# A change to a kernel

A Trainium2 kernel in raw Bass. Each change is traced through the code before it is run; then its result is given, and at the end why.

## The inputs

From the reference program:

~~~python
kernel_name = 'mk_adj_resnorm_d2_adj_r2_c0cbb4'
_drawn_inputs = setup_inputs
def setup_inputs(seed: int=0):
    np.random.seed(seed)
    _w = jnp.asarray
    def _rec_inputs():
        import jax
        import jax.numpy as jnp
        _gk = jax.random.key(seed)
        x = -0.006082 + 1.001 * jax.random.normal(jax.random.fold_in(_gk, 1), (64, 128, 64), jnp.float32)
        _a = jax.random.bernoulli(jax.random.fold_in(_gk, 2), 0.125, (64, 128, 128))
        _a = jnp.logical_or(_a, jnp.swapaxes(_a, -1, -2))
        _a = jnp.logical_or(_a, jnp.eye(128, dtype=bool))
        _af = _a.astype(jnp.float32)
        _af = _af * jax.random.uniform(jax.random.fold_in(_gk, 3), (64, 128, 128), jnp.float32, 0.05, 4.42607)
        adj = _af
        return (x, adj)
    x, adj = _rec_inputs()
    def _L0_gnn_setup():
        import jax, jax.numpy as jnp
        import numpy as np
        key = jax.random.key(seed)
        ks = jax.random.split(key, 6)
        B, N, F, H, O = (2, 256, 64, 192, 64)
        x = jax.random.normal(ks[0], (B, N, F), dtype=jnp.float32)
        adj = jax.random.normal(ks[1], (B, N, N), dtype=jnp.float32)
        W1 = jax.random.normal(ks[2], (2 * F, H), dtype=jnp.float32) * (1.0 / np.sqrt(2 * F))
        b1 = jax.random.normal(ks[3], (H,), dtype=jnp.float32) * 0.02
        W2 = jax.random.normal(ks[4], (H, O), dtype=jnp.float32) * (1.0 / np.sqrt(H))
        b2 = jax.random.normal(ks[5], (O,), dtype=jnp.float32) * 0.02
        return {'x': x, 'adj': adj, 'W1': W1, 'b1': b1, 'W2': W2, 'b2': b2}
    _L0_gnn_all = _L0_gnn_setup()
    _L0_gnn_in = {k: v for k, v in _L0_gnn_all.items() if k in ('W1', 'b1', 'W2', 'b2')}
    del _L0_gnn_all
    def _L1_gnn_setup():
        import jax, jax.numpy as jnp
        import numpy as np
        B, L, C, OUT = (32, 512, 64, 64)
        BN_EPS = 1e-05
        key = jax.random.key(seed)
        kH, kA, kW = jax.random.split(key, 3)
        H = jax.random.normal(kH, (B, L, C), dtype=jnp.float32)
        A = jax.random.uniform(kA, (B, L, L), dtype=jnp.float32)
        gamma = jnp.ones((C,), jnp.float32)
        beta = jnp.zeros((C,), jnp.float32)
        W = jax.random.normal(kW, (C, OUT), dtype=jnp.float32) * 0.05
        b = jnp.zeros((OUT,), jnp.float32)
        return {'H': H, 'A': A, 'gamma': gamma, 'beta': beta, 'W': W, 'b': b}
    _L1_gnn_all = _L1_gnn_setup()
    _L1_gnn_in = {k: v for k, v in _L1_gnn_all.items() if k in ('gamma', 'beta', 'W', 'b')}
    del _L1_gnn_all
    return {'x': x, 'adj': adj, 'L0_gnn_W1': _L0_gnn_in['W1'], 'L0_gnn_b1': _L0_gnn_in['b1'], 'L0_gnn_W2': _L0_gnn_in['W2'], 'L0_gnn_b2': _L0_gnn_in['b2'], 'L1_gnn_gamma': _L1_gnn_in['gamma'], 'L1_gnn_beta': _L1_gnn_in['beta'], 'L1_gnn_W': _L1_gnn_in['W'], 'L1_gnn_b': _L1_gnn_in['b']}
def setup_inputs(seed=0):
    import zlib
    import numpy as np
    out = dict(_drawn_inputs(seed))
    spreads = {'L1_gnn_gamma': (1.0, 0.2), 'L1_gnn_beta': (0.0, 0.1), 'L1_gnn_b': (0.0, 0.1)}
    factors = {'L0_gnn_b1': 6.339, 'L0_gnn_b2': 8.0}
    for name, (base, spread) in spreads.items():
        noise = np.random.default_rng([zlib.crc32(name.encode()), seed]).standard_normal(out[name].shape)
        drawn = base * np.exp(spread * noise) if base else spread * noise
        out[name] = jnp.asarray(drawn.astype(out[name].dtype))
    for name, factor in factors.items():
        out[name] = (out[name] * factor).astype(out[name].dtype)
    return out
~~~

## The kernel

This version passes the check below. Parts that the changes do not touch are left out, as marked.

~~~python
import concourse.bass as bass
from concourse import mybir
from contextlib import ExitStack
def gnn_kernel(nc, x, adj, W1, b1, W2, b2, gamma, beta, W, bvec, out):
    f32, bf16 = mybir.dt.float32, mybir.dt.bfloat16
    ALU, ACT, AX = mybir.AluOpType, mybir.ActivationFunctionType, mybir.AxisListType
    NB, N, F = x.shape
    H = W1.shape[1]
    EPS = 1e-5
    HU = 4
    UNITS = H // HU
    SETS = 8
    C1, HQ = 3, 2
    HH = H // 2
    HALF_UNITS = UNITS // 2
    PARTS = 3
    PROWS, QROWS = PARTS, PARTS * HU
    QP0 = PROWS * SETS
    BANKS = 4
    LAG = 4
    RING = 4
    BIG = float(2 ** 60)
    PAIRS = NB // 2
    EU = UNITS // 2
    WLOADS, QSTORES = SETS, C1
    assert UNITS == SETS * C1 * HQ and N == 128 and 2 * F == 128
    ctx = ExitStack()
    with ctx:
        def sb(name, shape, dt=f32):
            return ctx.enter_context(nc.sbuf_tensor(name, shape, dt))
        def sem(name):
            return ctx.enter_context(nc.semaphore(name))
        GB = 8
        GROUPS = NB // GB
# ... lines 35 to 40 left out
        x_all = sb("x_all", [128, NB, F])
# ... lines 42 to 84 left out
        gb = sb("gb", [128, 2])
        havg = sb("havg", [128, 128])
        hdif = sb("hdif", [128, 128])
        bn_st = sb("bn_st", [128, 8, 6])
        bn_mv = sb("bn_mv", [128, 2])
# ... lines 90 to 94 left out
        ones_bf = sb("ones_bf", [PARTS, N], bf16)
        nsd_all = sb("nsd_all", [128, NB])
        l1_tiles = [t[:, :, :, :, :].rearrange("p c s q k -> p (c s q k)").rearrange(
            "p (t b f) -> p t b f", b=GB, f=F) for t in wq]
        xe, zz = ([l1_tiles[i][:, g] for g in range(GROUPS)] for i in range(2))
        g_st = [sb(f"g_st{i}", [128, GB, 6]) for i in range(2)]
        g_mv = [sb(f"g_mv{i}", [128, GB, 2]) for i in range(2)]
        g_scale = [sb(f"g_scale{i}", [128, GB]) for i in range(2)]
        g_shift = [sb(f"g_shift{i}", [128, GB]) for i in range(2)]
        d_bank = [ctx.enter_context(nc.psum_tensor(f"d_bank{i}", [128, 512], f32)) for i in range(BANKS)]
        s_bank = [ctx.enter_context(nc.psum_tensor(f"s_bank{i}", [128, 512], f32)) for i in range(2)]
        bx = ctx.enter_context(nc.psum_tensor("bx", [128, 512], f32))
        by = ctx.enter_context(nc.psum_tensor("by", [128, 512], f32))
        x_bank = [d_bank[0], d_bank[1], s_bank[0], s_bank[1]]
        a_bank = [d_bank[2], d_bank[3], bx, by]
        q_dram = [nc.dram_tensor(f"q_scratch{i}", (SETS, HU, PARTS, C1, HQ * N), f32, kind="Internal").ap()
                  for i in range(2)]
        p_dram = [nc.dram_tensor(f"p_scratch{i}", (PARTS, HH, HQ * N), f32, kind="Internal").ap()
# ... lines 113 to 122 left out
        at_psum, at_copied = sem("at_psum"), sem("at_copied")
        t_psum, t_copied, tq_split, tp_split = (sem(n) for n in ("t_psum", "t_copied", "tq_split", "tp_split"))
        pq_psum, pq_copied, q_split = sem("pq_psum"), sem("pq_copied"), sem("q_split")
        q_stored, p_stored = sem("q_stored"), sem("p_stored")
        wq_loaded, mv_loaded = sem("wq_loaded"), sem("mv_loaded")
        d_done, masks_made = sem("d_done"), sem("masks_made")
        d_for_act, d_for_dve = sem("d_for_act"), sem("d_for_dve")
        act_ind, dve_ind, contracted = sem("act_ind"), sem("dve_ind"), sem("contracted")
        s_copied, hm_step, hm_ready = sem("s_copied"), sem("hm_step"), sem("hm_ready")
        hmt_psum, hmt_copied, l0_psum, l0_added = (sem(n) for n in ("hmt_psum", "hmt_copied", "l0_psum", "l0_added"))
        ln_step, x1_ready, x1_kept = sem("ln_step"), sem("x1_ready"), sem("x1_kept")
        x1t_psum, x1t_copied = sem("x1t_psum"), sem("x1t_copied")
        t_step, q_step, pow_consts = sem("t_step"), sem("q_step"), sem("pow_consts")
        var_ready, rstd_step, rstd_ready = sem("var_ready"), sem("rstd_step"), sem("rstd_ready")
        bn_var, bn_rstd = sem("bn_var"), sem("bn_rstd")
        stats_made, bn_ready, bn_comb, wbn_ready, e_psum = sem("stats_made"), sem("bn_ready"), sem("bn_comb"), sem("wbn_ready"), sem("e_psum")
        shift_ready, e_ready = sem("shift_ready"), sem("e_ready")
        rs_ready, less_ready, at_scaled = sem("rs_ready"), sem("less_ready"), sem("at_scaled")
        nmask_made, ones_made, centred = sem("nmask_made"), sem("ones_made"), sem("centred")
        nsd_made = sem("nsd_made")
        xw_psum, xe_ready, ax_psum = sem("xw_psum"), sem("xe_ready"), sem("ax_psum")
        zz_ready, zl_ready = sem("zz_ready"), sem("zl_ready")
        y2_ready, g_mv_ready = sem("y2_ready"), sem("g_mv_ready")
        g_step, g_ready, yf_ready = sem("g_step"), sem("g_ready"), sem("yf_ready")
        out_stored = sem("out_stored")
        block = ctx.enter_context(nc.Block())
        def hi(ap):
            return ap.bitcast(bf16)
        def graphs(eng, program):
            program(0, 0, True, False)
            program(1, 1, False, False)
            with eng.Fori(1, PAIRS - 1) as pair:
                program(2 * pair, 0, False, False)
                program(2 * pair + 1, 1, False, False)
            program(NB - 2, 0, False, False, True)
            program(NB - 1, 1, False, True, True)
        @block.sync
        def _(sp):
            sp.dma_start(x_in[:, :, :], x[0:2].rearrange("b j f -> j b f")).then_inc(x_loaded, 16)
            w1_v = W1.rearrange("(t f) h -> f t h", t=2)
            sp.dma_start(w_raw[0:F], w1_v).then_inc(w1_in, 16)
            sp.dma_start(w_raw[F:128], w1_v).then_inc(w1_in, 16)
            sp.dma_start(b1_row[:, :], b1.rearrange("(a h) -> a h", a=1)).then_inc(b_in, 16)
            sp.dma_start(a_in[0][:, :], adj[0]).then_inc(a_loaded[0], 16)
            sp.dma_start(b2_row[:, :], b2.rearrange("(a h) -> a h", a=1)).then_inc(b_in, 16)
            sp.dma_start(a_in[1][:, :], adj[1]).then_inc(a_loaded[1], 16)
            sp.dma_start(w2_sb[:, :, :], W2.rearrange("(t h) o -> h t o", t=2)).then_inc(w2_in, 16)
            def value(v):
                if isinstance(v, int):
                    return v
                reg = sp.alloc_register()
                sp.reg_mov(reg, v)
                return sp.snap(reg, donate=True)
            def counts(n):
                return {"parts": value(n + 1), "wq_before": value(16 * WLOADS * (n - 1)),
                        "mv_before": value(16 * (n - 1)), "d_before": value(EU * (n - 1)),
                        "q_stored": value(16 * QSTORES * (n + 1)), "p_stored": value(16 * (n + 1))}
            def operands(cnt, par, first_use):
# ... lines 181 to 190 left out
                if first_use:
                    sp.wait_ge(wq_init[par], C1)
                    sp.wait_ge(mv_init[par], 1)
                else:
                    sp.wait_ge(d_for_dve, cnt["d_before"])
                sp.wait_ge(q_stored, cnt["q_stored"])
# ... lines 197 to 202 left out
            operands(counts(0), 0, True)
            def graph(b, par, first, last, last_pair=False):
                ahead, done, pairs_done = value(b + 2), value(b + 1), value(b // 2 + 1)
                cnt = counts(b + 1)
                if not last_pair:
                    sp.wait_ge(at_psum, done)
                    sp.wait_ge(d_done, done)
                    sp.dma_start(a_in[par][:, :], adj[bass.ds(ahead, 1)].rearrange("a j k -> (a j) k"))\
                        .then_inc(a_loaded[par], 16)
                if par == 0 and not last_pair:
                    sp.wait_ge(xt_psum, pairs_done)
                    sp.dma_start(x_in[:, :, :], x[bass.ds(ahead, 2)].rearrange("b j f -> j b f"))\
                        .then_inc(x_loaded, 16)
                if not last:
                    operands(cnt, 1 - par, first)
                if first:
                    sp.dma_start(x_all[:, :, :], x.rearrange("b j f -> j b f")).then_inc(x_all_in, 16)
                    for i in range(2):
                        rows = slice(F * i, F * i + F)
                        sp.dma_start(lw[rows], W).then_inc(l1_in, 16)
                        sp.dma_start(gb[rows, 0:1], gamma.rearrange("(c a) -> c a", a=1)).then_inc(l1_in, 16)
                        sp.dma_start(gb[rows, 1:2], beta.rearrange("(c a) -> c a", a=1)).then_inc(l1_in, 16)
                    sp.dma_start(lb_row[:, :], bvec.rearrange("(a h) -> a h", a=1)).then_inc(l1_in, 16)
            graphs(sp, graph)
            for g in range(GROUPS):
                sp.wait_ge(yf_ready, g + 1)
                sp.dma_start(out[GB * g:GB * g + GB].rearrange("b j o -> j b o"), x_all[:, GB * g:GB * g + GB])\
                    .then_inc(out_stored, 16)
            sp.wait_ge(out_stored, 16 * GROUPS)
        @block.gpsimd
        def _(pool):
            steps = [0]
            def link(ins):
                steps[0] += 1
                ins.then_inc(pool_step, 1)
                pool.wait_ge(pool_step, steps[0])
            link(nc.gpsimd.memset(ident[:, :], 0.0))
            nc.gpsimd.affine_select(out=ident[:, :], in_=ident[:, :], compare_op=ALU.not_equal, fill=1.0,
                                    base=0, pattern=[[-1, 128]], channel_multiplier=1).then_inc(ident_ready, 1)
            link(nc.gpsimd.memset(pat_w[:, :], 0.0))
            for i in range(PROWS):
                link(nc.gpsimd.affine_select(out=pat_w[:, :], in_=pat_w[:, :], compare_op=ALU.not_equal, fill=1.0,
                                             base=-SETS * i, pattern=[[-1, SETS]], channel_multiplier=1))
            rows = SETS * PARTS
            link(nc.gpsimd.memset(pat_m[:, :], 1.0))
            link(nc.gpsimd.affine_select(out=pat_m[:, :], in_=pat_m[:, :], compare_op=ALU.is_ge, fill=0.0,
                                         base=-QP0, pattern=[[-rows, HU]], channel_multiplier=1))
            nc.gpsimd.affine_select(out=pat_m[:, :], in_=pat_m[:, :], compare_op=ALU.is_ge, fill=0.0,
                                    base=QP0 + rows - 1, pattern=[[rows, HU]], channel_multiplier=-1)\
                .then_inc(pats_ready, 1)
            nc.gpsimd.memset(ones_n[:, :], 1.0).then_inc(ones_made, 1)
# ... lines 254 to 257 left out
            def split_t(n, par):
                for t in (1, 0):
                    pool.wait_ge(t_copied, 2 * n + 2 - t)
                    for i in range(1, PARTS):
                        part = tparts[par][:, i, t].rearrange("p q k -> p (q k)")
                        before = tparts[par][:, i - 1, t].rearrange("p q k -> p (q k)")
                        if i == 2:
                            pool.wait_ge(t_step, 2 * n + (1 if t else 2))
                        nc.gpsimd.tensor_tensor(part, before, hi(before)[:, 1::2], ALU.subtract)\
                            .then_inc(t_step if i == 1 else tq_split if t else tp_split, 1)
            def split_q(n, par):
                pool.wait_ge(pq_copied, n + 1)
                nc.gpsimd.tensor_tensor(pn[par][:, :], pn[par][:, :], b1_all[:, :], ALU.add).then_inc(q_step, 1)
                for i in range(1, PARTS):
                    t = qn[par]
                    if i == 2:
                        pool.wait_ge(q_step, 2 * n + 2)
                    nc.gpsimd.tensor_tensor(t[:, i], t[:, i - 1], hi(t[:, i - 1])[:, 1::2], ALU.subtract)\
                        .then_inc(q_step if i == 1 else q_split, 1)
            def degree_power(n, par):
                pool.wait_ge(d_done, n + 1)
                nc.gpsimd.tensor_tensor(rs_now[par][:, :], d_now[par][:, :], half_down[:, 0:1], ALU.pow)\
                    .then_inc(rs_ready, 1)
            def subtract_identity(n):
                pool.wait_ge(at_copied, n + 1)
                if not (isinstance(n, int) and n == 0):
                    pool.wait_ge(at_scaled, n)
                nc.gpsimd.tensor_tensor(at_less[:, :], at_raw[:, :], ident[:, :], ALU.subtract)\
                    .then_inc(less_ready, 1)
            def complement(n, par):
                pool.wait_ge(masks_made, n + 1)
                nc.gpsimd.tensor_tensor(nmask[par][:, :], ones_n[:, :], mask[par][:, :], ALU.subtract)\
                    .then_inc(nmask_made, 1)
            def finish_hm(o, par, first):
                pool.wait_ge(s_copied, 2 * o + 2)
                if not first:
                    pool.wait_ge(hmt_psum, o)
                nc.gpsimd.tensor_tensor(hm[:, :, :], pn[par][:, :].rearrange("p (t h) -> p t h", t=2),
                                        sums[par][:, :, PARTS], ALU.mult).then_inc(hm_step, 1)
                for i in range(PARTS):
                    pool.wait_ge(hm_step, PARTS * o + i + 1)
                    nc.gpsimd.tensor_tensor(hm[:, :, :], hm[:, :, :], sums[par][:, :, i], ALU.subtract)\
                        .then_inc(hm_ready if i == PARTS - 1 else hm_step, 1)
            def apply_norm(o, par):
                nc.gpsimd.tensor_tensor(x1[:, par], x1[:, par], ln_mv[:, 0:1].broadcast_to([128, F]), ALU.subtract)\
                    .then_inc(centred, 1)
                pool.wait_ge(centred, o + 1)
                pool.wait_ge(rstd_ready, o + 1)
                nc.gpsimd.tensor_tensor(x1[:, par], x1[:, par], ln_rstd[:, 0:1].broadcast_to([128, F]), ALU.mult)\
                    .then_inc(x1_ready, 1)
            def rstd(o):
                pool.wait_ge(var_ready, o + 1)
                nc.gpsimd.tensor_tensor(ln_var[:, :], ln_mv[:, 1:2], eps[:, 0:1], ALU.add).then_inc(rstd_step, 1)
                pool.wait_ge(rstd_step, o + 1)
                nc.gpsimd.tensor_tensor(ln_rstd[:, :], ln_var[:, :], half_down[:, 0:1], ALU.pow)\
                    .then_inc(rstd_ready, 1)
# ... lines 314 to 320 left out
            split_q(0, 0)
            def graph(b, par, first, last, last_pair=False):
                if not last:
                    split_t(b + 1, 1 - par)
# ... lines 325 to 337 left out
            def keep_x1(b):
                pool.wait_ge(x1_ready, b)
                pool_copy = nc.gpsimd.tensor_copy(x_all[:, bass.ds(b - 2, 2)], x1[:, :, :])
                pool_copy.then_inc(x1_kept, 1)
# ... lines 342 to 347 left out
            def add_x(g):
                pool.wait_ge(zl_ready, g + 1)
                if g == 0:
                    pool.wait_ge(x1_kept, PAIRS)
                nc.gpsimd.tensor_tensor(x_all[:, GB * g:GB * g + GB], zz[g], x_all[:, GB * g:GB * g + GB], ALU.add)\
                    .then_inc(y2_ready, 1)
            def scale_shift(g):
                i = g % 2
                pool.wait_ge(g_mv_ready, g + 1)
                if g >= 2:
                    pool.wait_ge(yf_ready, g - 1)
                nc.gpsimd.tensor_tensor(g_scale[i][:, :], g_mv[i][:, :, 1], half_down[:, 0:GB], ALU.pow)\
                    .then_inc(g_step, 1)
                pool.wait_ge(g_step, g + 1)
                nc.gpsimd.tensor_tensor(g_shift[i][:, :], g_mv[i][:, :, 0], g_scale[i][:, :], ALU.mult)\
                    .then_inc(g_ready, 1)
            for g in range(GROUPS + 1):
                if g < GROUPS:
# ... lines 366 to 369 left out
        def _(act):
            def fill_mv(i):
                nc.scalar.activation(mv[i][:, :, :, :, :].rearrange("p h c q k -> p h (c q k)"),
                                     pat_m[:, :].unsqueeze(2).broadcast_to([128, HU, C1 * HQ * N]), ACT.Copy)\
                    .then_inc(mv_init[i], 1)
            def fill_wq(i, c):
                nc.scalar.activation(wq[i][:, c].rearrange("p s q k -> p s (q k)"),
                                     pat_w[:, :].unsqueeze(2).broadcast_to([128, SETS, HQ * N]), ACT.Copy)\
                    .then_inc(wq_init[i], 1)
            def copy_xt(pair):
                act.wait_ge(xt_psum, pair + 1)
                nc.scalar.activation(xt[:, :], by[:, 0:N], ACT.Copy).then_inc(xt_copied, 1)
            def copy_t_q(n, par, first_use):
                act.wait_ge(t_psum, n + 1)
                if not first_use:
                    act.wait_ge(q_stored, 16 * QSTORES * (n - 1))
                    act.wait_ge(p_stored, 16 * (n - 1))
                nc.scalar.activation(tparts[par][:, 0, 1].rearrange("p q k -> p (q k)"),
                                     bx[0:HH, HQ * N:2 * HQ * N], ACT.Copy).then_inc(t_copied, 1)
            def copy_t_p(par):
                for q in range(HQ):
                    ins = nc.scalar.activation(tparts[par][:, 0, 0, q], bx[0:HH, N * q:N * q + N], ACT.Identity,
                                               bias=b1t_all[:, q:q + 1])
                ins.then_inc(t_copied, 1)
            def copy_at(n, first_use):
                act.wait_ge(at_psum, n + 1)
                if not first_use:
                    act.wait_ge(masks_made, n)
                    act.wait_ge(less_ready, n)
                nc.scalar.activation(at_raw[:, :], by[:, 0:N], ACT.Copy).then_inc(at_copied, 1)
            def scale_at(n, par):
                act.wait_ge(less_ready, n + 1)
                act.wait_ge(rs_ready, n + 1)
                nc.scalar.activation(at_all[:, bass.ds(n, 1)].rearrange("p a k -> p (a k)"), at_less[:, :],
                                     ACT.Identity, scale=rs_now[par][:, 0:1]).then_inc(at_scaled, 1)
            def copy_pq(n, par, first_use):
                act.wait_ge(pq_psum, n + 1)
                if not first_use:
                    act.wait_ge(contracted, UNITS * (n - 1))
                    act.wait_ge(hm_ready, n - 1)
                nc.scalar.activation(pn[par][:, :], bx[:, 0:H], ACT.Copy)
                nc.scalar.activation(qn[par][:, 0], bx[:, H:2 * H], ACT.Copy).then_inc(pq_copied, 1)
            def copy_sums(b, par, half, first_use):
                act.wait_ge(contracted, UNITS * b + HALF_UNITS * (half + 1))
                if not first_use and half == 0:
                    act.wait_ge(hm_ready, b - 1)
                nc.scalar.activation(sums[par][:, half].rearrange("p i h -> p (i h)"),
                                     s_bank[half][:, 0:(PARTS + 1) * HH], ACT.Copy).then_inc(s_copied, 1)
            def copy_hmt(o, first_use):
                act.wait_ge(hmt_psum, o + 1)
                if not first_use:
                    act.wait_ge(l0_psum, o)
                nc.scalar.activation(hm_t[:, :, :].rearrange("p t k -> p (t k)"), by[0:HH, 0:2 * N], ACT.Copy)\
                    .then_inc(hmt_copied, 1)
            def copy_x1t(pair):
                act.wait_ge(x1t_psum, pair + 1)
                nc.scalar.activation(x1t_all[:, bass.ds(pair, 1)].rearrange("p a k -> p (a k)"), by[:, 0:N], ACT.Copy)\
                    .then_inc(x1t_copied, 1)
# ... lines 428 to 439 left out
            nc.scalar.preload_act_table(ACT.Sigmoid)
            def graph(b, par, first, last, last_pair=False):
                for v in range(EU):
                    act.wait_ge(d_for_act, EU * b + v + 1)
                    if not (first and v < RING):
                        act.wait_ge(contracted, UNITS * b + 2 * (v - RING) + 1)
                    nc.scalar.activation(ind_a[v % RING][:, :], d_bank[2 * v % BANKS][:, :], ACT.Sigmoid, scale=BIG)\
                        .then_inc(act_ind, 1)
                    if v == 0 and not last:
                        copy_t_q(b + 1, 1 - par, first)
                    if v == 1 and not last:
                        copy_t_p(1 - par)
                    if v == 4 and not first:
                        copy_sums(b - 1, 1 - par, 1, True)
                    if v == 6 and not last:
                        copy_at(b + 1, False)
                    if v == 9 and first:
                        scale_at(0, 0)
                    if v == 21 and not last:
                        scale_at(b + 1, 1 - par)
                    if v == 11 and not first:
                        copy_hmt(b - 1, isinstance(b, int) and b == 1)
                    if v == 14:
                        copy_sums(b, par, 0, isinstance(b, int) and b < 2)
                    if v == 17 and not last:
                        copy_pq(b + 1, 1 - par, first)
                    if v == 19 and par == 0 and not last_pair:
                        copy_xt(b // 2 + 1)
                    if v == 23 and par == 0 and not first:
                        copy_x1t(b // 2 - 1)
            graphs(act, graph)
            copy_sums(NB - 1, 1, 1, True)
            copy_hmt(NB - 1, False)
            copy_x1t(PAIRS - 1)
            def copy_xe(g):
                act.wait_ge(xw_psum, g + 1)
                nc.scalar.activation(xe[g].rearrange("p b f -> p (b f)"), x_bank[g % 4][:, :], ACT.Copy)\
                    .then_inc(xe_ready, 1)
            def normalise(g):
                act.wait_ge(g_ready, g + 1)
                for k in range(GB):
                    y = x_all[:, GB * g + k]
                    ins = nc.scalar.activation(y, y, ACT.Identity, bias=g_shift[g % 2][:, k:k + 1],
                                               scale=g_scale[g % 2][:, k:k + 1])
                ins.then_inc(yf_ready, 1)
            AHEAD = 5
            for g in range(AHEAD):
                copy_xe(g)
            for g in range(GROUPS):
                if g + AHEAD < GROUPS:
                    copy_xe(g + AHEAD)
                normalise(g)
        @block.vector
        def _(dve):
            steps = [0]
            def link(ins):
                steps[0] += 1
                ins.then_inc(dve_step, 1)
                dve.wait_ge(dve_step, steps[0])
            nc.vector.memset(ones[:, :], 1.0)
            nc.vector.memset(ones_bf[:, :], 1.0)
            for i in range(2):
                nc.vector.memset(w_nat[i][:, :, :], 0.0)
                nc.vector.memset(w_t[i][:, :, :, :], 0.0)
            link(nc.vector.memset(w_bn[:, :, :], 0.0))
            dve.wait_ge(ident_ready, 1)
            nc.vector.tensor_scalar(neg_big[:, :], ident[:, :], -BIG, None, ALU.mult)
            dve.wait_ge(w1_in, 32)
            nc.vector.tensor_tensor(w_sign[:, 0], w_raw[:, 0], w_raw[:, 1], ALU.add)
            link(nc.vector.tensor_scalar(w_sign[:, 1], w_raw[:, 1], -1.0, None, ALU.mult))
            dve.wait_ge(b_in, 32)
            nc.vector.tensor_copy(w_diff[:, :, :], w_sign[:, :, :])
            link(nc.vector.tensor_copy(b1_diff[:, :], b1_row[:, :]))
            def even_units(ap, a, b):
                return ap.rearrange("p (v k h) -> p v k h", k=2, h=HU)[:, a:b, 0]
            for dst, src in ((w_diff[:, 0], w_sign[:, 0]), (w_diff[:, 1], w_sign[:, 1]),
                             (b1_diff[:, :], b1_row[:, :])):
                ins = nc.vector.tensor_tensor(even_units(dst, BANKS // 2, EU), even_units(src, BANKS // 2, EU),
                                              even_units(src, 0, EU - BANKS // 2), ALU.subtract)
            link(ins)
            def reorder(dst, src):
                for q in range(HQ):
                    ins = nc.vector.tensor_copy(
                        dst[:, q].rearrange("p (m c) -> p c m", c=C1),
                        src.rearrange("p (c q m) -> p c q m", c=C1, q=HQ)[:, :, q])
                return ins
            def weights(i):
                rows = slice(F * i, F * i + F)
                for t in range(2):
                    ins = reorder(w_t[i][rows, t], w_diff[rows, t])
                ins.then_inc(w_t_ready, 1)
                nc.vector.tensor_copy(w_nat[i][rows, 0], w_sign[rows, 0])
                nc.vector.tensor_copy(w_nat[i][rows, 1], w_raw[rows, 1]).then_inc(weights_ready, 1)
            def fill_wq(i, c):
                dve.wait_ge(pats_ready, 1)
                nc.vector.tensor_copy(wq[i][:, c].rearrange("p s q k -> p s (q k)"),
                                      pat_w[:, :].unsqueeze(2).broadcast_to([128, SETS, HQ * N]))\
                    .then_inc(wq_init[i], 1)
# ... lines 538 to 543 left out
            nc.vector.tensor_copy(b1_all[:, :], s_bank[0][:, 0:H])
            link(nc.vector.tensor_copy(b2_parts[:, 0], s_bank[0][:, H:H + F]))
            link(nc.vector.tensor_tensor(b2_parts[:, 1], b2_parts[:, 0], hi(b2_parts[:, 0])[:, 1::2], ALU.subtract))
            nc.vector.tensor_tensor(b2_parts[:, 2], b2_parts[:, 1], hi(b2_parts[:, 1])[:, 1::2], ALU.subtract)\
                .then_inc(bias_ready, 1)
            def degree(n, par):
                dve.wait_ge(a_loaded[par], 16 * (n // 2 + 1))
                nc.vector.tensor_reduce(d_now[par][:, :], a_in[par][:, :], AX.X, ALU.add).then_inc(d_done, 1)
            def make_masks(n, par):
                dve.wait_ge(at_copied, n + 1)
                at = at_raw[:, :]
                nc.vector.tensor_scalar(mask[par][:, :], at, 0.0, None, ALU.is_gt).then_inc(masks_made, 1)
            def negative_root(n, par):
                dve.wait_ge(rs_ready, n + 1)
                nc.vector.scalar_tensor_tensor(out=nsd_all[:, bass.ds(n, 1)], in0=d_now[par][:, :], scalar=-1.0,
                                               in1=rs_now[par][:, :], op0=ALU.mult, op1=ALU.mult)\
                    .then_inc(nsd_made, 1)
            def norm_step(o, par, k):
                xo = x_all[:, bass.ds(o, 1)].rearrange("p a f -> p (a f)")
                if k == 0:
                    dve.wait_ge(l0_psum, o + 1)
                    if isinstance(o, int) and o == 0:
                        dve.wait_ge(x_all_in, 16)
                    if par == 0 and not (isinstance(o, int) and o == 0):
                        dve.wait_ge(x1_kept, o // 2)
                        dve.wait_ge(x1t_psum, o // 2)
                    nc.vector.tensor_tensor(x1[:, par], xo, bx[:, 0:F], ALU.add).then_inc(l0_added, 1)
                elif k == 1:
                    dve.wait_ge(l0_added, o + 1)
# ... lines 573 to 579 left out
            for c in range(C1 - 1):
                fill_wq(1, c)
            def graph(b, par, first, last, last_pair=False):
                for w in range(EU):
                    if w == 16 and not first:
# ... lines 585 to 587 left out
                    dve.wait_ge(d_for_dve, EU * b + w + 1)
                    if not (first and w < RING):
                        dve.wait_ge(contracted, UNITS * b + 2 * (w - RING) + 2)
                    nc.vector.scalar_tensor_tensor(
                        out=ind_v[w % RING][:, :].rearrange("p (h k) -> p h k", k=N),
                        in0=d_bank[(2 * w + 1) % BANKS][:, :].rearrange("p (h k) -> p h k", k=N), scalar=0.0,
                        in1=mask[par][:, :].unsqueeze(1).broadcast_to([128, HU, N]),
                        op0=ALU.is_gt, op1=ALU.mult).then_inc(dve_ind, 1)
                    if w == 0 and not last:
                        degree(b + 1, 1 - par)
                    if w in (14, 15, 16) and not first:
                        norm_step(b - 1, 1 - par, w - 14)
                    if w == 17 and not last:
                        make_masks(b + 1, 1 - par)
                    if w == 11 and not last:
                        negative_root(b + 1, 1 - par)
                    if last_pair and w % 6 == 5 and (w // 6 < 3 or last):
                        chunk_stats(4 * par + w // 6 - par)
            def chunk_stats(i):
                w = PAIRS * N // 8
                dve.wait_ge(x1t_copied, (i + 1) * PAIRS // 8)
                nc.vector.bn_stats(bn_st[:, i], x1t_all[:, :, :].rearrange("p a k -> p (a k)")[:, w * i:w * i + w])\
                    .then_inc(stats_made, 1)
            graphs(dve, graph)
            link(nc.vector.memset(havg[:, :], 0.0))
            link(nc.vector.memset(hdif[:, :], 0.0))
            for i in range(2):
                for j in range(2):
                    r, c = slice(F * i, F * i + F), slice(F * j, F * j + F)
                    src = ident[r, r]
                    link(nc.vector.tensor_scalar(havg[r, c], src, 0.5, None, ALU.mult))
                    link(nc.vector.tensor_scalar(hdif[r, c], src, -0.5 if i else 0.5, None, ALU.mult))
            dve.wait_ge(s_copied, 2 * NB)
            dve.wait_ge(hmt_psum, NB - 1)
            dve.wait_ge(hm_ready, NB - 1)
            link(nc.vector.tensor_tensor(hm[:, :, :], pn[1][:, :].rearrange("p (t h) -> p t h", t=2),
                                         sums[1][:, :, PARTS], ALU.mult))
            for i in range(PARTS):
                ins = nc.vector.tensor_tensor(hm[:, :, :], hm[:, :, :], sums[1][:, :, i], ALU.subtract)
                if i < PARTS - 1:
                    link(ins)
            ins.then_inc(hm_ready, 1)
            for k in range(3):
                if k == 2:
                    dve.wait_ge(x1_ready, NB - 1)
                    dve.wait_ge(ln_step, NB)
                norm_step(NB - 1, 1, k)
            chunk_stats(7)
            dve.wait_ge(stats_made, 8)
            nc.vector.bn_aggr(bn_mv[:, :], bn_st[:, :, :].rearrange("p a b -> p (a b)")).then_inc(bn_ready, 1)
            dve.wait_ge(bn_comb, 1)
            link(nc.vector.tensor_copy(bn[:, 0:3], bx[:, 0:3]))
            link(nc.vector.tensor_tensor(bn[:, 3:4], bn[:, 2:3], bn[:, 2:3], ALU.mult))
            nc.vector.tensor_scalar(bn[:, 3:4], bn[:, 3:4], bn[:, 1:2], EPS, ALU.add, ALU.add).then_inc(bn_var, 1)
            dve.wait_ge(bn_rstd, 1)
            dve.wait_ge(l1_in, 112)
            link(nc.vector.tensor_tensor(bn[:, 5:6], bn[:, 4:5], gb[:, 0:1], ALU.mult))
            for i in range(2):
                r = slice(F * i, F * i + F)
                ins = nc.vector.tensor_scalar(w_bn[r, i], lw[r], bn[r, 5:6], None, ALU.mult)
            ins.then_inc(wbn_ready, 1)
            link(nc.vector.tensor_tensor(bn[:, 6:7], bn[:, 0:1], bn[:, 5:6], ALU.mult))
            link(nc.vector.tensor_tensor(bn[:, 7:8], gb[:, 1:2], bn[:, 6:7], ALU.subtract))
            nc.vector.tensor_copy(shift[:, :], bn[0:F, 7:8].broadcast_to([F, PARTS])).then_inc(shift_ready, 1)
            dve.wait_ge(e_psum, 1)
            link(nc.vector.tensor_copy(e_parts[:, 0], by[0:PARTS, 0:F]))
            for i in range(1, PARTS):
                link(nc.vector.tensor_tensor(e_parts[:, i], e_parts[:, i - 1], hi(e_parts[:, i - 1])[:, 1::2],
                                             ALU.subtract))
            link(nc.vector.tensor_scalar(e_sel[:, :], e_parts[:, 0], ident[0:PARTS, 0:1], None, ALU.mult))
            for i in range(1, PARTS):
                ins = nc.vector.scalar_tensor_tensor(out=e_sel[:, :], in0=e_parts[:, i], scalar=ident[0:PARTS, i:i + 1],
                                                     in1=e_sel[:, :], op0=ALU.mult, op1=ALU.add)
                if i < PARTS - 1:
                    link(ins)
            ins.then_inc(e_ready, 1)
            def grouped(bank):
                return bank[:, :].rearrange("p (b f) -> p b f", f=F)
            def scale_ax(g):
                dve.wait_ge(ax_psum, g + 1)
                if g == 0:
                    dve.wait_ge(nsd_made, NB)
                nc.vector.tensor_tensor(zz[g], grouped(a_bank[g % 4]),
                                        nsd_all[:, GB * g:GB * g + GB].unsqueeze(2).broadcast_to([128, GB, F]),
                                        ALU.mult).then_inc(zz_ready, 1)
            def leaky(g):
                dve.wait_ge(zz_ready, g + 1)
                nc.vector.scalar_tensor_tensor(out=zz[g], in0=zz[g], scalar=0.01, in1=zz[g],
                                               op0=ALU.mult, op1=ALU.max).then_inc(zl_ready, 1)
            def stats(g):
                i = g % 2
                dve.wait_ge(y2_ready, g + 1)
                for k in range(GB):
                    ins = nc.vector.bn_stats(g_st[i][:, k], x_all[:, GB * g + k])
                link(ins)
                if g >= 2:
                    dve.wait_ge(g_ready, g - 1)
                for k in range(GB):
                    ins = nc.vector.bn_aggr(g_mv[i][:, k], g_st[i][:, k])
                link(ins)
                nc.vector.tensor_scalar(g_mv[i][:, :, 0], g_mv[i][:, :, 0], -1.0, None, ALU.mult)
                nc.vector.tensor_scalar(g_mv[i][:, :, 1], g_mv[i][:, :, 1], EPS, None, ALU.add).then_inc(g_mv_ready, 1)
            for g in range(GROUPS + 1):
                if g < GROUPS:
                    scale_ax(g)
                    leaky(g)
                if g >= 1:
                    stats(g - 1)
        @block.tensor
        def _(pe):
            def transpose_xt(pair):
                pe.wait_ge(x_loaded, 16 * (pair + 1))
                nc.tensor.transpose(by[:, 0:N], x_in[:, :, :].rearrange("p b f -> p (b f)"), ident[:, :])\
                    .then_inc(xt_psum, 1)
            def transpose_at(n, par):
                pe.wait_ge(a_loaded[par], 16 * (n // 2 + 1))
                nc.tensor.transpose(by[:, 0:N], a_in[par][:, :], ident[:, :]).then_inc(at_psum, 1)
            def project_t(n, par):
                for t in range(2):
                    for q in range(HQ):
                        k = (HQ * t + q) * N
                        ins = nc.tensor.matmul(bx[0:HH, k:k + N], w_t[par][:, t, q], xt[:, :], start=True, stop=True)
                ins.then_inc(t_psum, 1)
            def project_pq(n, par):
                nc.tensor.matmul(bx[:, 0:2 * H], xt[:, :], w_nat[par][:, :, :].rearrange("p t h -> p (t h)"),
                                 start=True, stop=True).then_inc(pq_psum, 1)
            def transpose_hm(o):
                pe.wait_ge(hm_ready, o + 1)
                for t in range(2):
                    ins = nc.tensor.transpose(by[0:HH, N * t:N * t + N], hm[:, t], ident[:, :])
                ins.then_inc(hmt_psum, 1)
            def layer0(o, par):
                pe.wait_ge(hmt_copied, o + 1)
                for t in range(2):
                    nc.tensor.matmul(bx[:, 0:F], hm_t[:, t], w2_sb[:, t], start=(t == 0), stop=False)
                for i in range(PARTS):
                    ins = nc.tensor.matmul(bx[:, 0:F], mask[par][:, :], hi(b2_parts[:, i])[:, 1::2],
                                           start=False, stop=(i == PARTS - 1))
                ins.then_inc(l0_psum, 1)
            def transpose_x1(pair):
                pe.wait_ge(x1_ready, 2 * pair + 2)
                nc.tensor.transpose(by[:, 0:N], x1[:, :, :].rearrange("p b f -> p (b f)"), ident[:, :])\
                    .then_inc(x1t_psum, 1)
            def contract(u, par):
                ring = ind_v if u % 2 else ind_a
                half, col = divmod(HU * u, HH)
                sums_out = s_bank[half][:, 0:(PARTS + 1) * HH].rearrange("p (i h) -> p i h", i=PARTS + 1)
                qv = hi(qn[par][:, :, :].rearrange("p i h -> p (i h)")).rearrange(
                    "p (i h e) -> p i h e", i=PARTS + 1, e=2)
                for h in range(HU):
                    ins = nc.tensor.matmul(sums_out[:, :, col + h],
                                           ring[(u // 2) % RING][:, N * h:N * h + N],
                                           qv[:, :, HU * u + h, 1], start=True, stop=True)
                ins.then_inc(contracted, 1)
            def difference(u, par):
# ... lines 743 to 752 left out
                nc.tensor.matmul(bank[:, :].rearrange("p (h k) -> p h k", k=N), wv, m, start=bool(u % 2), stop=True,
                                 skip_group_check=True)\
                    .then_inc(d_for_dve if u % 2 else d_for_act, 1)
            pe.wait_ge(ident_ready, 1)
            transpose_xt(0)
# ... lines 758 to 773 left out
            pe.wait_ge(bias_ready, 1)
            def graph(b, par, first, last, last_pair=False):
                for u in range(UNITS):
                    if u == 0 and not last:
# ... lines 778 to 791 left out
                    if u == 22 and not first:
                        if last:
                            pe.wait_ge(x1t_copied, b // 2)
                        else:
                            pe.wait_ge(at_copied, b + 2)
                        transpose_hm(b - 1)
                    if u == 28 and not first:
                        if last:
                            pe.wait_ge(pq_copied, b + 1)
                        else:
                            pe.wait_ge(t_copied, 2 * b + 4)
                        layer0(b - 1, 1 - par)
                    if u == 34 and not last:
                        if first:
                            pe.wait_ge(t_copied, 2 * b + 4)
                        else:
                            pe.wait_ge(l0_added, b)
                        project_pq(b + 1, 1 - par)
                    if u == 38 and par == 0 and not last_pair:
                        if first:
                            pe.wait_ge(at_copied, b + 2)
                        else:
                            pe.wait_ge(hmt_copied, b)
                        transpose_xt(b // 2 + 1)
                    if u == 45 and par == 0 and not first:
                        if last_pair:
                            pe.wait_ge(hmt_copied, b)
                        else:
                            pe.wait_ge(xt_copied, b // 2 + 2)
                        transpose_x1(b // 2 - 1)
# ... lines 822 to 825 left out
                    if not (first and u < BANKS):
                        pe.wait_ge(dve_ind if u % 2 else act_ind, EU * b + u // 2 - 1)
                    difference(u, par)
                    if u == LAG:
# ... lines 830 to 838 left out
            graphs(pe, graph)
            pe.wait_ge(act_ind, EU * NB)
            pe.wait_ge(dve_ind, EU * NB)
            for u in range(UNITS - LAG, UNITS):
                contract(u, 1)
            pe.wait_ge(hmt_copied, NB - 1)
            transpose_hm(NB - 1)
            pe.wait_ge(l0_added, NB - 1)
            layer0(NB - 1, 1)
            transpose_x1(PAIRS - 1)
            pe.wait_ge(bn_ready, 1)
            nc.tensor.matmul(bx[:, 0:2], havg[:, :], bn_mv[:, :], start=True, stop=True)
            nc.tensor.matmul(bx[:, 2:3], hdif[:, :], bn_mv[:, 0:1], start=True, stop=True).then_inc(bn_comb, 1)
            def project_x(g):
                if g >= 4:
                    pe.wait_ge(xe_ready, g - 3)
                for k in range(GB // 2):
                    nc.tensor.matmul(x_bank[g % 4][:, 2 * F * k:2 * F * k + 2 * F],
                                     x1t_all[:, GB // 2 * g + k], w_bn[:, :, :].rearrange("p a f -> p (a f)"),
                                     start=(k == 0), stop=False, skip_group_check=True)
            def add_e(g):
                nc.tensor.matmul(x_bank[g % 4][:, :].rearrange("p (b f) -> p b f", f=F), ones_bf[:, :],
                                 hi(e_sel[:, :])[:, 1::2].unsqueeze(1).broadcast_to([PARTS, GB, F]),
                                 start=False, stop=True, skip_group_check=True).then_inc(xw_psum, 1)
            pe.wait_ge(wbn_ready, 1)
            project_x(0)
            pe.wait_ge(shift_ready, 1)
            nc.tensor.matmul(by[0:PARTS, 0:F], shift[:, :], lw[0:F], start=True, stop=False)
            nc.tensor.matmul(by[0:PARTS, 0:F], ones[:, 0:PARTS], lb_row[:, :], start=False, stop=True)\
                .then_inc(e_psum, 1)
            project_x(1)
            pe.wait_ge(e_ready, 1)
            for g in range(2):
                add_e(g)
            for g in range(2, 4):
                project_x(g)
                add_e(g)
            for g in range(GROUPS):
                if g == 0:
                    pe.wait_ge(at_scaled, NB)
                pe.wait_ge(xe_ready, g + 1)
                if g >= 4:
                    pe.wait_ge(zz_ready, g - 3)
                for k in range(GB):
                    ins = nc.tensor.matmul(a_bank[g % 4][:, F * k:F * k + F], at_all[:, GB * g + k],
                                           xe[g][:, k], start=True, stop=True)
                ins.then_inc(ax_psum, 1)
                if g + 4 < GROUPS:
                    project_x(g + 4)
                    add_e(g + 4)
_INS = ["x", "adj", "L0_gnn_W1", "L0_gnn_b1", "L0_gnn_W2", "L0_gnn_b2",
        "L1_gnn_gamma", "L1_gnn_beta", "L1_gnn_W", "L1_gnn_b"]
_OUTS = [((64, 128, 64), "float32")]
def kernel(**inputs):
    import numpy as _np
    import concourse.bacc as _bacc
    from concourse import mybir as _mybir
    from concourse.bass_utils import run_bass_kernel_spmd as _run
    nc = _bacc.Bacc("TRN2", target_bir_lowering=False, num_devices=1)
    arrays, args = {}, []
    for name in _INS:
        a = _np.ascontiguousarray(inputs[name])
        arrays[f"in_{name}_dram"] = a
        args.append(nc.dram_tensor(f"in_{name}_dram", a.shape, _mybir.dt.from_np(a.dtype), kind="ExternalInput").ap())
    for i, (shape, dtype) in enumerate(_OUTS):
        dt = _mybir.dt.from_np(_np.dtype(dtype))
        args.append(nc.dram_tensor(f"out_{i}_dram", shape, dt, kind="ExternalOutput").ap())
    gnn_kernel(nc, *args)
    r = _run(nc, [arrays], core_ids=[0])
    return r.results[0]["out_0_dram"]
~~~

## The check

Each version is built for the chip and then run in the instruction-level simulator with its race detector on. The run must end, and the outputs must be finite and agree with the reference within bounds. A version can fail by a data race, a semaphore race, a deadlock, NaN or inf, wrong values, a read of memory that it has not written, or a refusal by the build. The simulator fills memory that was never written with NaN and refuses most reads of bytes that still belong to an earlier tile.

## Change 1, to the kernel above

~~~diff
--- before.py
+++ after.py
@@ -225,7 +225,7 @@
                     sp.dma_start(lb_row[:, :], bvec.rearrange("(a h) -> a h", a=1)).then_inc(l1_in, 16)
             graphs(sp, graph)
             for g in range(GROUPS):
-                sp.wait_ge(yf_ready, g + 1)
+                sp.wait_ge(yf_ready, g + (2 if g == GROUPS - 1 else 1))
                 sp.dma_start(out[GB * g:GB * g + GB].rearrange("b j o -> j b o"), x_all[:, GB * g:GB * g + GB])\
                     .then_inc(out_stored, 16)
             sp.wait_ge(out_stored, 16 * GROUPS)
@@ -477,7 +477,8 @@
                     .then_inc(xe_ready, 1)
             def normalise(g):
                 act.wait_ge(g_ready, g + 1)
-                for k in range(GB):
+                last = g == GROUPS - 1
+                for k in range(0, GB, 2 if last else 1):
                     y = x_all[:, GB * g + k]
                     ins = nc.scalar.activation(y, y, ACT.Identity, bias=g_shift[g % 2][:, k:k + 1],
                                                scale=g_scale[g % 2][:, k:k + 1])
@@ -609,14 +610,15 @@
                 nc.vector.bn_stats(bn_st[:, i], x1t_all[:, :, :].rearrange("p a k -> p (a k)")[:, w * i:w * i + w])\
                     .then_inc(stats_made, 1)
             graphs(dve, graph)
-            link(nc.vector.memset(havg[:, :], 0.0))
+            nc.vector.memset(havg[:, :], 0.0)
             link(nc.vector.memset(hdif[:, :], 0.0))
             for i in range(2):
                 for j in range(2):
                     r, c = slice(F * i, F * i + F), slice(F * j, F * j + F)
                     src = ident[r, r]
-                    link(nc.vector.tensor_scalar(havg[r, c], src, 0.5, None, ALU.mult))
-                    link(nc.vector.tensor_scalar(hdif[r, c], src, -0.5 if i else 0.5, None, ALU.mult))
+                    nc.vector.tensor_scalar(havg[r, c], src, 0.5, None, ALU.mult)
+                    ins = nc.vector.tensor_scalar(hdif[r, c], src, -0.5 if i else 0.5, None, ALU.mult)
+            link(ins)
             dve.wait_ge(s_copied, 2 * NB)
             dve.wait_ge(hmt_psum, NB - 1)
             dve.wait_ge(hm_ready, NB - 1)
@@ -693,6 +695,13 @@
                     leaky(g)
                 if g >= 1:
                     stats(g - 1)
+            dve.wait_ge(g_ready, GROUPS)
+            i = (GROUPS - 1) % 2
+            for k in range(1, GB, 2):
+                y = x_all[:, GB * (GROUPS - 1) + k]
+                ins = nc.vector.tensor_scalar(y, y, g_scale[i][:, k:k + 1], g_shift[i][:, k:k + 1],
+                                              ALU.mult, ALU.add)
+            ins.then_inc(yf_ready, 1)
         @block.tensor
         def _(pe):
             def transpose_xt(pair):
@@ -870,12 +879,10 @@
             pe.wait_ge(e_ready, 1)
             for g in range(2):
                 add_e(g)
-            for g in range(2, 4):
-                project_x(g)
-                add_e(g)
+            project_x(2)
+            add_e(2)
+            pe.wait_ge(at_scaled, NB)
             for g in range(GROUPS):
-                if g == 0:
-                    pe.wait_ge(at_scaled, NB)
                 pe.wait_ge(xe_ready, g + 1)
                 if g >= 4:
                     pe.wait_ge(zz_ready, g - 3)
@@ -883,9 +890,9 @@
                     ins = nc.tensor.matmul(a_bank[g % 4][:, F * k:F * k + F], at_all[:, GB * g + k],
                                            xe[g][:, k], start=True, stop=True)
                 ins.then_inc(ax_psum, 1)
-                if g + 4 < GROUPS:
-                    project_x(g + 4)
-                    add_e(g + 4)
+                if g + 3 < GROUPS:
+                    project_x(g + 3)
+                    add_e(g + 3)
 _INS = ["x", "adj", "L0_gnn_W1", "L0_gnn_b1", "L0_gnn_W2", "L0_gnn_b2",
         "L1_gnn_gamma", "L1_gnn_beta", "L1_gnn_W", "L1_gnn_b"]
 _OUTS = [((64, 128, 64), "float32")]
~~~

### Trace

1. The hunks in the diff's order.
   - sync, final stores: the wait on `yf_ready` becomes 2..8 → unchanged `g + 1` for g = 0..6, and 9 for g = 7 (GROUPS = 64 / 8 = 8). It guards DMA reads of `x_all`.
   - scalar, `normalise`: group 7 handles only k = 0, 2, 4, 6 of `x_all[:, 56 + k]`. The increment of `yf_ready` stays.
   - vector, after `graphs`: links are removed around `havg` and `hdif` (`dve_step`).
   - vector, end: waits for `g_ready` at 8, four in-place `tensor_scalar` on `x_all[:, 57, 59, 61, 63]`, one increment of `yf_ready`.
   - tensor: `project_x(3)`/`add_e(3)` move into the loop, and the wait on `at_scaled` moves ahead of it.
   - tensor, loop tail: lookahead 4 becomes 3 (`x_bank`, `xw_psum`).
   (The first wait list reads: g + 1 gives 1..7 for g = 0..6, then 9.)

2. Total of `yf_ready`. The ScalarEngine adds 1 per `normalise(g)`, eight in all; the VectorEngine adds 1. The sum is 9, so the last wait of 9 can be met, and only by all nine increments. For group 7 both halves must then be done before the store. The store of group 7 is properly guarded.

3. Do the other waits still identify their increments? `yf_ready` now has two producers. Waiters are sync (1..7, 9) and `scale_shift(g)` with `pool.wait_ge(yf_ready, g - 1)` for g = 2..7, that is 1..6. The VectorEngine's increment follows `dve.wait_ge(g_ready, GROUPS)`, so 8 is needed. The eighth `g_ready` comes from `scale_shift(7)`, which first waits for `yf_ready` at 6. Before the VectorEngine's increment exists only ScalarEngine increments count, so 6 means `normalise(0)` to `normalise(5)` are complete. The Pool waits of 1..6 therefore stay unambiguous.

4. The sync wait of 7, for g = 6. Without the VectorEngine, 7 means `normalise(6)` is complete. After the change, value 6 plus the VectorEngine's 1 also gives 7. Is anything making `normalise(6)` precede that increment? The chain behind the VectorEngine's increment is: `g_ready` 8 ← `scale_shift(7)` ← `g_mv_ready` 8 and `yf_ready` 6. `g_mv_ready` 8 ← `stats(7)`, which waits `y2_ready` 8 and, as g >= 2, `g_ready` at 6. `y2_ready` 8 ← `add_x(7)` ← `zl_ready` 8 ← `ax_psum` 8 ← PE waits on `xe_ready` 8 and `zz_ready` 4. `xe_ready` 8 is `copy_xe(7)`, which in the ScalarEngine's queue stands before `normalise(2)` (AHEAD = 5). None of these names `normalise(6)`.

5. The schedule by hand: ScalarEngine holds in `normalise(6)`, which needs `g_ready` 7. Pool finishes `scale_shift(6)`, then `scale_shift(7)` with `yf_ready` = 6. The VectorEngine runs its four ops and increments to 7. Sync passes `wait_ge(yf_ready, 7)` and issues the store of `x_all[:, 48:56]`, while the ScalarEngine may still be writing those same graphs in place. Eight activations of 64 elements remain possible; only the ScalarEngine's queue orders them. So a wait of 7 can be met by either of two unordered increments. This is a semaphore race, with a DMA read against an ACT write behind it. Whether simulated timing happens to finish `normalise(6)` first does not create an ordering.

6. Removed links on the VectorEngine. `havg` memset is unlinked, then the linked `hdif` memset waits on `dve_step`. The Trainium skill (the VectorE page) states that the pipeline flush alone does not make a same-engine read-after-write safe, so what do these ops read? The eight `tensor_scalar` read only `ident`, made long before, and write disjoint quarters of `havg` and `hdif`. The overwrite of the zeroed `havg` comes after the wait on the later `hdif` memset of the same strict FIFO queue. The PE reads both after `bn_ready`, incremented after `link(ins)` on the last one. Closed by that link and the memset link.

7. New VectorEngine operands. `tensor_scalar(y, y, g_scale, g_shift, mult, add)` takes two [128, 1] pointer scalars, both fp32, in SBUF: legal. Values: `g_mv[...,0]` holds minus the mean, `g_shift` = minus mean times scale, so y·scale + shift equals the activation's form. `g_scale[1]`, `g_shift[1]` for group 7 are complete at `g_ready` 8. `x_all` of group 7 was written by `add_x(7)`, and `stats(7)` waited for `y2_ready` 8; its reads are behind a `link`. Odd k against the ScalarEngine's even k: disjoint columns.

8. The PE reorder. Before the loop `project_x(0..2)` are issued; trips g = 0..4 issue 3..7. At g = 0, `project_x(3)` uses `s_bank[1]`, `add_e(3)` has `e_ready`. At g = 1, `project_x(4)` reuses bank 0 after `xe_ready` 1. At g = 4, `project_x(7)` waits `xe_ready` 4. All eight are issued once and in order, so `xw_psum` reaches 8.

9. Could the shorter lookahead lock up? `normalise(0)` follows `copy_xe(5)`, which needs `project_x(5)`, issued in trip 2 after the matmuls for g = 2. Those need `xe_ready` 3 only. `scale_shift(2)` needs `yf_ready` 1, and trips 4 on need `zz_ready` 1 and up. `scale_ax(0)` depends on `ax_psum` 1 and `nsd_made`. `copy_xe(7)` needs trip 4, which needs `zz_ready` 1: available. No cycle.

10. The moved wait on `at_scaled`: it still precedes the first read of `at_all`, and its producers run inside the ScalarEngine's `graph` loop, before `copy_xe`. That loop does not depend on the tail's PE work. Banks `a_bank` 2 and 3 are `bx` and `by`; the reads of `bx[:, 0:3]` and `by[0:PARTS, 0:F]` lie before `wbn_ready` and `e_ready`, both waited for earlier.

11. Lines left out of `difference`, `graph`, `norm_step` and `operands` do not bear on `yf_ready` after the main loop; its printed uses are those listed, with the Pool loop's tail partly unseen.

12. Weighing. The PE reorder, the dropped links and the new arithmetic close. The one fault is step 4: threshold 7 of `yf_ready` no longer tells `normalise(6)` from the VectorEngine's half of group 7. The forecast is a report of a semaphore race, with a data race on `x_all[:, 48:56]` as its consequence and second candidate.

Verdict before the run: it fails with a semaphore race (chance of passing: 10 in 100).

### Result

The version failed with a semaphore race.

~~~text
SemaphoreRace: SP (I-306) waits for semaphore $189 yf_ready >= 7, which can be met by Activation (I-1605) (incremented it to 7) and also by Activation (I-1605) (incremented it to 7), Activation (I-1610) (incremented it to 9): on hardware the wait may pass after either.
~~~

## Trying a fix

Steps 4 and 5 found it: `yf_ready` ($189) at 7. I-1605 is `normalise(6)`, I-1610 is `normalise(7)`; their jump from 7 to 9 leaves 8 to the VectorEngine, which the message does not name. Its half needs a count of its own, without waiting for `normalise(6)`.

~~~diff
--- before.py
+++ after.py
@@ -145,5 +145,5 @@
         y2_ready, g_mv_ready = sem("y2_ready"), sem("g_mv_ready")
         g_step, g_ready, yf_ready = sem("g_step"), sem("g_ready"), sem("yf_ready")
-        out_stored = sem("out_stored")
+        out_stored, yo_ready = sem("out_stored"), sem("yo_ready")
         block = ctx.enter_context(nc.Block())
         def hi(ap):
@@ -226,5 +226,7 @@
             graphs(sp, graph)
             for g in range(GROUPS):
-                sp.wait_ge(yf_ready, g + (2 if g == GROUPS - 1 else 1))
+                sp.wait_ge(yf_ready, g + 1)
+                if g == GROUPS - 1:
+                    sp.wait_ge(yo_ready, 1)
                 sp.dma_start(out[GB * g:GB * g + GB].rearrange("b j o -> j b o"), x_all[:, GB * g:GB * g + GB])\
                     .then_inc(out_stored, 16)
@@ -702,5 +704,5 @@
                 ins = nc.vector.tensor_scalar(y, y, g_scale[i][:, k:k + 1], g_shift[i][:, k:k + 1],
                                               ALU.mult, ALU.add)
-            ins.then_inc(yf_ready, 1)
+            ins.then_inc(yo_ready, 1)
         @block.tensor
         def _(pe):
~~~

`yf_ready` returns to one producer and a total of 8, so 7 means `normalise(6)` and the Pool waits keep their meaning. The last store waits for 8 and for `yo_ready` at 1, covering even and odd graphs. One more semaphore is taken; $189 leaves likely room below 256. A fault in the dropped links or the PE reorder could still have been hidden, but both close when traced. Chance of passing: 90 in 100.

The patched version passed the check.

The pass confirms that `yf_ready` with one producer and `yo_ready` for the VectorEngine's half satisfy the check; the patched version was not run on a chip. The patch cures the fault. It adds no wait for `normalise(6)` to the VectorEngine and gives up one more semaphore but no part of the change. No other printed place shows the slip. The dropped links and the PE reorder passed only together with it, so neither is proven alone.

## Why change 1 failed

The deciding rule is settled for a wait for at least a count: an increment that the wait did not count, but that can stand in for a counted one, races when it is ordered neither after the wait nor after the increments that were counted. The code supplies the unordered pair: the VectorEngine's increment comes after `yf_ready` at 6, through `scale_shift(7)`, but nothing orders it against `normalise(6)` or against the wait for 7. Before the change every increment of `yf_ready` came from the ScalarEngine's one queue, so each count named its group.

A chip could be harmed: the DMA could read `x_all[:, 48:56]` while `normalise(6)` still writes it (not run).

The trace in hindsight. The forecast was right, and step 4 decided it. Step 1's "becomes 2..8" is false; the step corrects it itself. Steps 2, 3 and 8 hold when recounted: a total of 9, Pool waits of 1..6 and eight `project_x` calls. Step 11 leaves the unseen tail of the Pool loop open. The pass of the patched version keeps the dropped links, the PE reorder and the new VectorEngine arithmetic, so no fault of theirs showed in the simulator. The data race named second is not in the printed message.

To carry over. When a second engine increments the same progress semaphore, check every lower threshold as well as the last: its increment can stand in for an earlier group's unless it is ordered after the wait or after the increments that the wait counts.
